# A change to a kernel

A Trainium2 kernel in raw Bass. Each change is traced through the code before it is run; then its result is given, and at the end why.

## The inputs

From the reference program:

~~~python
kernel_name = 'mk_audio_tower_d2_tok_audfeat1024_r4_0099a7'
~~~

The reference program's inputs, by name, type and shape:

~~~text
x: float32 [64, 256, 256]
L0_tok_conv_w: float32 [256, 256, 16]
L0_tok_conv_b: float32 [256]
L0_tok_proj_w: float32 [256, 768]
L0_tok_proj_b: float32 [256]
L0_tok_ln_g: float32 [256]
L0_tok_ln_b: float32 [256]
L0_tok_pos_table: float32 [4096, 256]
L0_attn_time_decay: float32 [256]
L0_attn_time_first: float32 [256]
L0_attn_time_mix_k: float32 [256]
L0_attn_time_mix_v: float32 [256]
L0_attn_time_mix_r: float32 [256]
L0_attn_Wk: float32 [256, 256]
L0_attn_Wv: float32 [256, 256]
L0_attn_Wr: float32 [256, 256]
L0_attn_Wo: float32 [256, 256]
L0_ffn_gate_w: float32 [256, 8]
L0_ffn_gate_b: float32 [8]
L0_ffn_expert_w: float32 [8, 256, 256]
L0_ffn_expert_b: float32 [8, 256]
L1_attn_w_ih_0: float32 [1024, 256]
L1_attn_w_hh_0: float32 [1024, 256]
L1_attn_b_0: float32 [1024]
L1_attn_w_ih_1: float32 [1024, 256]
L1_attn_w_hh_1: float32 [1024, 256]
L1_attn_b_1: float32 [1024]
L1_attn_proj_w: float32 [256, 256]
L1_attn_proj_b: float32 [256]
L1_attn_ln_g: float32 [256]
L1_attn_ln_b: float32 [256]
L1_ffn_w_gate: float32 [704, 256]
L1_ffn_w_up: float32 [704, 256]
L1_ffn_w_down: float32 [256, 704]
~~~

## The kernel

This version passes the check below. Parts that the changes do not touch are left out, as marked.

~~~python
from contextlib import ExitStack
import concourse.bass as bass
from concourse import mybir
F32 = mybir.dt.float32
I32 = mybir.dt.int32
ALU = mybir.AluOpType
ACT = mybir.ActivationFunctionType
AX_X = mybir.AxisListType.X
P = 128
SEQ, T, D = 64, 16, 256
BS = 16
ROWS = SEQ * T
TILES = ROWS // P
DC = D // P
CH = 4
CR = ROWS // CH
CT = CR // P
KQ = 4
G = 2
GR = ROWS // G
GT = GR // P
GS = SEQ // G
TP = T + 1
E = 8
INNER = 704
HALF = INNER // 2
IC = (INNER + P - 1) // P
GB = -(-2 * INNER // 512)
GU = 2 * INNER // P
WP = T - 2
BLK = 16
WN = -(-(GU * D + DC * INNER) // (WP * BLK)) * BLK
EPS = 1e-5
RSQRT_SEED = float(0x5F3759DF)
STICKY = 1.0 - 2.0 ** -23
MAGIC = 2.0 ** 22
def program(nc, a, out):
    with ExitStack() as ctx:
        def sb(name, shape, dt=F32):
            return ctx.enter_context(nc.sbuf_tensor(name, shape, dt))
        def sem(name):
            return ctx.enter_context(nc.semaphore(name))
# ... lines 43 to 70 left out
        lprojw = sb("lprojw", [P, DC, D])
        gatew = sb("gatew", [P, DC, E])
        expb = sb("expb", [E, D])
        wd_t = arena[:, 30848:32384].rearrange("p (c d) -> p c d", c=IC)
        ewm = arena[:, 26016:27104].rearrange("p (c r) -> p c r", c=DC)
        h = sb("h", [P, TILES, D])
        xn = sb("xn", [P, TILES, D])
        ident = sb("ident", [P, P])
        rows = sb("rows", [P, 6, D])
        pos = sb("pos", [P, D])
        gateb = sb("gateb", [P, E])
        cols = sb("cols", [P, 6, DC])
        ewu = sb("ewu", [P, 2, DC])
        lbias = arena[:, 12448:13472].rearrange("p (l m) -> p l m", l=2)
        bst = sb("bst", [P, TILES, 6])
        mv = sb("mv", [P, TILES, 2])
        rs = sb("rs", [P, 4, TILES])
        lg = sb("lg", [P, 3, GT, E])
        lgs = sb("lgs", [P, 3, GT])
        wT = sb("wT", [E, GR])
        ones8 = sb("ones8", [P, 1])
        hT = [sb("h0T", [P, 2, DC, SEQ]), sb("h1T", [P, 2, DC, SEQ])]
        hrow = sb("hrow", [P, 2, P])
        xstep = sb("xstep", [P, 2, DC, SEQ])
        cst = sb("cst", [P, 2, DC * SEQ])
        ff = arena[:, 21920:25440].rearrange("p (a i) -> p a i", a=5)
        ff_steps, ff_silu = ff[:, 3], ff[:, 4]
        ff_scale = arena[:, 25440:25440 + 3 * 2 * INNER // BLK]
        gat = ff[:, 0:2, 0:512]
        act = ff[:, 2:4, 0:512]
        ltmp = arena[:, 24736:25760].rearrange("p (l a b) -> p l a b", l=2, a=4)
        bsc = arena[:, 32384:32768].rearrange("p (a b) -> p a b", a=2)
        ps = ctx.enter_context(nc.psum_tensor("ps", [P, 8, 512], F32))
        yt = comb[:, :, :, :].rearrange("p a b c -> p (a b c)")[:, 0:2048].rearrange("p (c s t) -> p c s t", c=DC, s=SEQ)
        hqt = comb[:, :, :, :].rearrange("p a b c -> p (a b c)")[:, 2048:2048 + IC * P].rearrange("p (c r) -> p c r", c=IC)
        bscf = bsc[:, :, :].rearrange("p a b -> p (a b)")
# ... lines 107 to 109 left out
        xflat = xtp[:, :, :, :].rearrange("p c s t -> p (c s t)")
        wf_tmp, wf_x = xflat[:, 0:WN], xflat[:, WN:2 * WN]
        xtp4 = xflat[:, 0:2048].rearrange("p (j d) -> p j d", j=TILES)
# ... lines 113 to 179 left out
        xq_diff = sem("xq_diff")
# ... lines 181 to 186 left out
        wqt_ready = sem("wqt_ready")
        state_zero = sem("state_zero")
        l_sum = [sem("l0_sum"), sem("l1_sum")]
        l_pre = [sem("l0_pre"), sem("l1_pre")]
        l_act = [sem("l0_act"), sem("l1_act")]
        l_cell = [sem("l0_cell"), sem("l1_cell")]
        cell_part = [sem("l0_cell_part"), sem("l1_cell_part")]
        l_tanh = [sem("l0_tanh"), sem("l1_tanh")]
        l_h = [sem("l0_h"), sem("l1_h")]
        y_copied = sem("y_copied")
        lp_ready = sem("lp_ready")
        lp_bias = sem("lp_bias")
        gelu_ready = sem("gelu_ready")
        xq0_ready = sem("xq0_ready")
        xq_ready = sem("xq_ready")
        xqt_turned = sem("xqt_turned")
        xqt_ready = sem("xqt_ready")
        gu_ready = sem("gu_ready")
        silu_ready = sem("silu_ready")
        gu_used = sem("gu_used")
        hq_ready = sem("hq_ready")
# ... lines 208 to 211 left out
        dve_chain = sem("dve_chain")
        pool_chain = sem("pool_chain")
        act_chain = sem("act_chain")
        def ff_scales(j):
            n = INNER // BLK
            s = (j % 3) * 2 * n
            return ff_scale[:, s:s + n], ff_scale[:, s + n:s + 2 * n]
        def loads(c, q):
            return c // 2 + 1 - (c % 2 == 0 and q == 0)
        def bc(ap, shape):
            return ap.to_broadcast(shape)
        block = ctx.enter_context(nc.Block())
        @block.sync
        def _(sp):
            def load_convw(q):
                sp.dma_start(convw[:, q * 4:q * 4 + 4], a["convw"][:, q * 4:q * 4 + 4]).then_inc(convw_in[q], 16)
# ... lines 228 to 259 left out
            for s in range(2):
                sp.wait_ge(out_done[s], 8 * TILES)
        @block.gpsimd
        def _(pool):
            count = [0]
            def link(ins):
                count[0] += 1
                ins.then_inc(pool_chain, 1)
                pool.wait_ge(pool_chain, count[0])
            link(pool.memset(ident[:], 0.0))
            pool.affine_select(out=ident[:], in_=ident[:], compare_op=ALU.not_equal, fill=1.0, base=0,
                               pattern=[[-1, P]], channel_multiplier=1).then_inc(ident_made, 1)
            pool.memset(xtp[:, :, :, 0:1], 0.0).then_inc(pads_made, 1)
            pool.memset(hT[0][:], 0.0).then_inc(hT_ready[0], 1)
            pool.memset(hT[1][:, 1], 0.0).then_inc(hT_ready[1], 1)
            pool.memset(hT[1][:, 0], 0.0).then_inc(y_copied, 1)
            pool.memset(cst[:], 0.0).then_inc(state_zero, 1)
            def deviations(c):
                pool.wait_ge(mean_ready, c + 1)
                for u in range(4):
                    n = 4 * c + u
                    cc, r0 = u // 2, (u % 2) * P
                    if n >= 4:
                        pool.wait_ge(ss_ready, n - 3)
                    pool.tensor_tensor(
                        dev[:, n % 4], xin[:, c % 2, :, cc, r0:r0 + P],
                        bc(mean[:, c % 2, cc * CR + r0:cc * CR + r0 + P].unsqueeze(1), [P, BS, P]),
                        ALU.subtract).then_inc(dev_ready, 1)
            for c in range(CH):
                deviations(c)
                if c == 1:
                    pool.wait_ge(small_in, NSMALL * 16)
                    pool.tensor_tensor(pos[:], pos[:], rows[:, 2, :], ALU.add).then_inc(pos_ready, 1)
            pool.wait_ge(ss_ready, 4 * CH)
            pool.wait_ge(conv_ready, CH)
# ... lines 295 to 304 left out
            def differences(g):
                pool.wait_ge(xtp_ready, 2 * g + 2)
                if g:
                    pool.wait_ge(mix_ready, 6 * g)
                for cc in range(DC):
                    pool.tensor_tensor(dif[:, cc].rearrange("p (s t) -> p s t", t=T),
                                       xtp[:, cc, g * GS:(g + 1) * GS, 1:TP], xtp[:, cc, g * GS:(g + 1) * GS, 0:T],
                                       ALU.subtract).then_inc(dif_ready, 1)
# ... lines 313 to 321 left out
            def step_input(t, slot):
                for cc in range(DC):
                    ins = pool.tensor_copy(xstep[:, slot, cc], xt[:, cc, bass.ds(t * SEQ, SEQ)])
                ins.then_inc(xstep_ready, 1)
            def keep_state(t, slot):
                pool.wait_ge(hT_ready[1], t + 2)
                pool.tensor_copy(yt[:, :, :, bass.ds(t, 1)], hT[1][:, slot].unsqueeze(3)).then_inc(y_copied, 1)
            pool.wait_ge(xt3_ready, G)
            step_input(0, 0)
# ... lines 331 to 334 left out
            def weights_unit(p):
                pool.wait_ge(ffw_in, 32)
                pool.wait_ge(wq_inv, p + 1)
                pool.tensor_tensor(wf_x.rearrange("p (b k) -> p b k", k=BLK),
                                   w_ff.rearrange("p (b k) -> p b k", k=BLK)[:, bass.ds(p * (WN // BLK), WN // BLK)],
                                   bc(wf_inv.unsqueeze(2), [P, WN // BLK, BLK]), ALU.mult).then_inc(wq_unit, 1)
            def weights_round(p):
                pool.wait_ge(wq_magic, p + 1)
                pool.tensor_tensor(wf_x, wf_x, wf_tmp, ALU.add).then_inc(wq_sum, 1)
                pool.wait_ge(wq_sum, p + 1)
                pool.tensor_tensor(wf_x, wf_x, wf_tmp, ALU.subtract).then_inc(wq_diff, 1)
                pool.wait_ge(ffw_in, 32)
                pool.wait_ge(wq_diff, p + 1)
                pool.tensor_tensor(w_ff.rearrange("p (b k) -> p b k", k=BLK)[:, bass.ds(p * (WN // BLK), WN // BLK)],
                                   wf_x.rearrange("p (b k) -> p b k", k=BLK),
                                   bc(wf_scale[1].unsqueeze(2), [P, WN // BLK, BLK]), ALU.mult).then_inc(wq_ready, 1)
            pool.wait_ge(x_used, 1)
            step_input(2, 0)
# ... lines 353 to 362 left out
                    step_input(w + 2, w % 2)
                weights_unit(w - 1)
                weights_round(w - 1)
                keep_state(w - 1, (w - 1) % 2)
            keep_state(T - 2, 0)
            keep_state(T - 1, 1)
            for j in range(GT, TILES):
                pool.wait_ge(gelu_ready, j + 1)
                pool.tensor_tensor(xn[:, j], xn[:, j], xtp4[:, j], ALU.add).then_inc(skip_added, 1)
            def times_blocks(x, factors, n, ready):
                xb = x.rearrange("p (b k) -> p b k", k=BLK)
                pool.tensor_tensor(xb, xb, bc(factors.unsqueeze(2), [P, n // BLK, BLK]), ALU.mult).then_inc(ready, 1)
            def inner_unit(j):
                pool.wait_ge(hq_inv, j + 1)
                times_blocks(ff[:, j % 3], ff_scales(j)[1], INNER, hq_unit)
            def inner_scaled(j):
                pool.wait_ge(hq_diff, j + 1)
                times_blocks(ff[:, j % 3], ff_scales(j)[0], INNER, hq_ready)
            def residual(j):
                pool.wait_ge(down_copied, j + 1)
                pool.tensor_tensor(res[:, j % 2, 0:D], res[:, j % 2, 0:D], h[:, j], ALU.add).then_inc(res_ready, 1)
            inner_unit(0)
            inner_scaled(0)
            inner_unit(1)
            pool.wait_ge(xq_diff, 1)
            times_blocks(xn[:, GT:TILES].rearrange("p j d -> p (j d)"), bscf[:, 192:192 + GT * D // BLK], GT * D, xq_ready)
            for j in range(2, TILES):
# ... lines 390 to 396 left out
        def _(act_e):
            e = act_e
            NS = [0]
            def small(dst, src):
                NS[0] += 1
                e.dma_start(dst, src).then_inc(small_in, 16)
            e.wait_ge(x_in[0][KQ - 1], 16)
            small(cols[:], a["cols"])
# ... lines 405 to 414 left out
            def keep_conv(c):
                if c == 0:
                    e.wait_ge(small_in, NSMALL * 16)
                if c >= 2:
                    e.wait_ge(proj_ready, c - 1)
                e.wait_ge(conv_ready, c + 1)
                for o in range(DC):
                    e.activation(comb[:, c % 2, o], ps[:, 2 * (c % 2) + o, 0:CR], ACT.Identity,
                                 bias=cols[:, 0, o:o + 1]).then_inc(conv_used, 1)
            def deviation(c):
                e.wait_ge(ss_ready, 4 * c + 4)
                e.activation(comb[:, c % 2, 2:4], ss[:, c % 2], ACT.Sqrt, scale=1.0 / (BS - 1)).then_inc(std_ready, 1)
            def evacuate_xtp(c):
                e.wait_ge(xt1_turned, c + 1)
                if c == 0:
                    e.wait_ge(pads_made, 1)
                for cc in range(DC):
                    ins = e.activation(xtp[:, cc, c * 16:(c + 1) * 16, 1:TP],
                                 ps[:, 4 + c, cc * CR:(cc + 1) * CR].rearrange("p (s t) -> p s t", s=16),
                                 ACT.Identity)
                ins.then_inc(xtp_ready, 1)
# ... lines 436 to 447 left out
            e.wait_ge(act_chain, 1)
            e.activation(ewu[:, 0, :], ewu[:, 0, :], ACT.Exp, scale=-1.0).then_inc(decay_exp, 1)
            evacuate_xtp(0)
            evacuate_xtp(1)
            for g in range(G):
# ... lines 453 to 461 left out
                e.wait_ge(kvr_ready, 3 * g + 3)
                e.activation(er[:], ps[:, 4:6], ACT.Exp, scale=-1.0).then_inc(exp_ready, 1)
                if g == 0:
                    evacuate_xtp(2)
                    evacuate_xtp(3)
            for g in range(G):
                e.wait_ge(xt2_turned, g + 1)
                e.activation(xt[:, :, g * GR:(g + 1) * GR], ps[:, 6:8], ACT.Identity).then_inc(xt2_ready, 1)
                e.wait_ge(logits_max, g + 1)
                e.activation(lg[:, 1], lg[:, 0], ACT.Exp).then_inc(logits_exp, 1)
                e.wait_ge(gates_turned, g + 1)
                e.activation(wT[:], ps[0:E, 5], ACT.Identity).then_inc(wT_ready, 1)
                if g == 0:
                    for n in range(GT * E):
# ... lines 476 to 492 left out
            def lstm_act(l, n):
                e.wait_ge(l_pre[l], n)
                G_, A_ = gat[:, l], act[:, l]
                e.activation(A_[:, 0:256], G_[:, 0:256], ACT.Exp).then_inc(l_act[l], 1)
                e.activation(A_[:, 256:384], G_[:, 256:384], ACT.Tanh).then_inc(l_act[l], 1)
                e.activation(A_[:, 384:512], G_[:, 384:512], ACT.Tanh, scale=0.5).then_inc(l_act[l], 1)
            def lstm_tanh(l, n):
                e.wait_ge(l_cell[l], n)
                e.activation(ltmp[:, l, 3, :], cst[:, l], ACT.Tanh).then_inc(l_tanh[l], 1)
            def keep_turned(l, n, slot):
                e.wait_ge(h_turned[l], n)
                if l == 1:
                    e.wait_ge(y_copied, n)
                e.activation(hT[l][:, slot].rearrange("p c b -> p (c b)"), ps[:, 4 + l, 0:P], ACT.Identity
                             ).then_inc(hT_ready[l], 1)
            def lstm_wave(w, slot):
                lstm_act(0, w + 1)
                lstm_tanh(0, w + 1)
                keep_turned(0, w + 1, slot)
                lstm_act(1, w)
                lstm_tanh(1, w)
# ... lines 514 to 521 left out
            for w in (T - 2, T - 1):
                keep_turned(1, w - 1, w % 2)
                lstm_wave(w, w % 2)
            keep_turned(1, T - 1, 0)
            lstm_act(1, T)
            lstm_tanh(1, T)
            keep_turned(1, T, 1)
            def gelu(g):
                for j in range(GT * g, GT * g + GT):
                    e.wait_ge(lp_bias, j + 1)
                    e.activation(xtp4[:, j], xtp4[:, j], ACT.Gelu).then_inc(gelu_ready, 1)
            gelu(0)
            for n in range(6):
                e.wait_ge(wq_turned, n + 1)
                if n < 3:
                    w = min(4, GU - 4 * n)
                    for cc in range(DC):
                        ins = e.activation(wgu_t[:, cc, 512 * n:512 * n + P * w], ps[:, 4 + cc, 0:P * w], ACT.Identity)
                elif n < 5:
                    i = n - 3
                    ins = e.activation(wd_t[:, 2 * i:2 * i + 2, :].rearrange("p a b -> p (a b)"), ps[:, 4 + i], ACT.Identity)
                else:
                    e.activation(wd_t[:, 4, :], ps[:, 6, 0:D], ACT.Identity).then_inc(wqt_ready, 1)
                    ins = e.activation(wd_t[0:64, 5, :], ps[0:64, 6, D:2 * D], ACT.Identity)
                ins.then_inc(wqt_ready, 1)
            gelu(1)
            def keep_xq(i):
                e.wait_ge(xqt_turned, i + 1)
                e.activation(xt[:, :, 2 * i * P:(2 * i + 2) * P],
                             ps[:, 7 if i == 1 else 6].rearrange("p (c r) -> p c r", c=DC),
                             ACT.Identity).then_inc(xqt_ready, 1)
            def silu(j):
                e.wait_ge(gu_ready, j + 1)
                if j >= 1:
                    e.wait_ge(gu_used, j)
                e.activation(ff_silu, ps[:, GB * (j % 2):GB * (j % 2 + 1)].rearrange("p a b -> p (a b)")[:, 0:INNER],
                             ACT.Silu).then_inc(silu_ready, 1)
            keep_xq(0)
            keep_xq(1)
            silu(0)
            silu(1)
            silu(2)
            for j in range(TILES):
                e.wait_ge(hqt_turned, j + 1)
                if j:
                    e.wait_ge(down_ready, j)
                e.activation(hqt[:, 0:4, :].rearrange("p a b -> p (a b)"), ps[:, 6], ACT.Identity).then_inc(hqt_ready, 1)
                e.activation(hqt[:, 4, :], ps[:, 7, 0:P], ACT.Identity).then_inc(hqt_ready, 1)
                e.activation(hqt[0:64, 5, :], ps[0:64, 7, P:2 * P], ACT.Identity).then_inc(hqt_ready, 1)
                if j + 3 < TILES:
                    silu(j + 3)
                e.wait_ge(down_ready, j + 1)
                if j >= 2:
                    e.wait_ge(out_done[j % 2], 16 * (j // 2))
                e.activation(res[:, j % 2, 0:D], ps[:, 7, D:2 * D], ACT.Identity).then_inc(down_copied, 1)
                if j == 0:
                    keep_xq(2)
                    keep_xq(3)
        @block.vector
        def _(e):
            count = [0]
            def link(ins):
                count[0] += 1
                ins.then_inc(dve_chain, 1)
                e.wait_ge(dve_chain, count[0])
            def stats(src, j0, n):
                for j in range(j0, j0 + n):
                    e.bn_stats(bst[:, j], src(j)).then_inc(dve_chain, 1)
                count[0] += n
                e.wait_ge(dve_chain, count[0])
                for j in range(j0, j0 + n):
                    e.bn_aggr(mv[:, j], bst[:, j]).then_inc(dve_chain, 1)
                count[0] += n
                e.wait_ge(dve_chain, count[0])
            def rsqrt(j0, n):
                v, y, t = rs[:, 0, j0:j0 + n], rs[:, 1, j0:j0 + n], rs[:, 2, j0:j0 + n]
                link(e.tensor_scalar(v, mv[:, j0:j0 + n, 1], EPS, None, ALU.add))
                link(e.tensor_scalar(t.bitcast(I32), v.bitcast(I32), 1, None, ALU.logical_shift_right))
                link(e.tensor_scalar(y.bitcast(I32), t.bitcast(I32), -1.0, RSQRT_SEED, ALU.mult, ALU.add))
                for _ in range(3):
                    link(e.tensor_tensor(t, y, y, ALU.mult))
                    link(e.scalar_tensor_tensor(t, t, -0.5, v, ALU.mult, ALU.mult))
                    link(e.scalar_tensor_tensor(y, t, 1.5, y, ALU.add, ALU.mult))
            def normalize(dst, src, j):
                return e.tensor_scalar(dst, src, mv[:, j, 0:1], rs[:, 1, j:j + 1], ALU.subtract, ALU.mult)
            def layernorm(dst, src, j0, n, done):
                stats(src, j0, n)
                rsqrt(j0, n)
                for j in range(j0, j0 + n):
                    normalize(dst(j), src(j), j).then_inc(done, 1)
            def links(ins, last):
                ins.then_inc(dve_chain, 1)
                count[0] += 1
                if last:
                    e.wait_ge(dve_chain, count[0])
            def affine(src, tmp, gain, dst, offset, j0, n):
                for j in range(j0, j0 + n):
                    links(e.scalar_tensor_tensor(tmp(j), src(j), mv[:, j, 0:1], gain, ALU.subtract, ALU.mult),
                          j == j0 + n - 1)
                for j in range(j0, j0 + n):
                    links(e.scalar_tensor_tensor(dst(j), tmp(j), rs[:, 1, j:j + 1], offset(j), ALU.mult, ALU.add),
                          j == j0 + n - 1)
            def tok_stats(g):
                j0 = GT * g
                if g == 0:
                    e.wait_ge(small_in, NSMALL * 16)
                    e.wait_ge(pos_ready, 1)
                for j in range(j0, j0 + GT):
                    if j % 2 == 0:
                        e.wait_ge(proj_ready, j // 2 + 1)
                    links(e.tensor_tensor(h[:, j], ps[:, 4 + j // 2, (j % 2) * D:(j % 2 + 1) * D], rows[:, 0, :],
                                          ALU.add), j == j0 + GT - 1)
                stats(lambda j: h[:, j], j0, GT)
                rsqrt(j0, GT)
            def tok_rest(g):
                j0, hj, xj = GT * g, (lambda j: h[:, j]), (lambda j: xn[:, j])
                affine(hj, xj, rows[:, 1, :], hj, lambda j: pos[:], j0, GT)
                layernorm(xj, hj, j0, GT, xn1_ready)
            def sums(c):
                for q in range(KQ):
                    e.wait_ge(x_in[c % 2][q], 16 * loads(c, q))
                s = mean[:, c % 2]
                link(e.tensor_reduce(s, xin[:, c % 2].rearrange("p k c r -> p (c r) k"), AX_X, ALU.add))
                e.tensor_scalar(s, s, 1.0 / BS, None, ALU.mult).then_inc(mean_ready, 1)
            def maxima(c):
                if c >= 2:
                    e.wait_ge(proj_ready, c - 1)
                e.tensor_reduce(comb[:, c % 2, 4:6].rearrange("p c r -> p (c r)"),
                                xin[:, c % 2].rearrange("p k c r -> p (c r) k"), AX_X, ALU.max).then_inc(max_ready, 1)
            def square_sums(c):
                for u in range(4):
                    n = 4 * c + u
                    cc, r0 = u // 2, (u % 2) * P
                    if u == 0 and c >= 2:
                        e.wait_ge(std_ready, c - 1)
                    e.wait_ge(sq_ready, n + 1)
                    e.tensor_reduce(ss[:, c % 2, cc, r0:r0 + P], dev[:, n % 4].rearrange("p k r -> p r k"),
                                    AX_X, ALU.add).then_inc(ss_ready, 1)
            def first_chunk():
                def half(i):
                    return xin[:, 0, i * BS // 2:(i + 1) * BS // 2].rearrange("p k c r -> p (c r) k")
# ... lines 663 to 685 left out
            def mixes(g):
                if g:
                    e.wait_ge(kvr_ready, 3 * g)
                e.wait_ge(dif_ready, 2 * g + 2)
                for i, m in enumerate((xk, xv, xr)):
                    for cc in range(DC):
                        d = dif[:, cc].rearrange("p (s t) -> p s t", t=T)
                        x0 = xtp[:, cc, g * GS:(g + 1) * GS, 0:T]
                        e.scalar_tensor_tensor(m[:, cc].rearrange("p (s t) -> p s t", t=T), d,
                                               cols[:, 3 + i, cc:cc + 1], x0, ALU.mult, ALU.add).then_inc(mix_ready, 1)
            def weighted_values(g):
                e.wait_ge(exp_ready, 2 * g + 1)
                e.wait_ge(kvr_ready, 3 * g + 2)
                for cc in range(DC):
                    kk = ek[:, cc].rearrange("p (s t) -> p s t", t=TP)[:, :, 1:TP]
                    e.tensor_tensor(ekv[:, cc].rearrange("p (s t) -> p s t", t=TP)[:, :, 1:TP], kk,
                                    ps[:, 2 + cc].rearrange("p (s t) -> p s t", t=T), ALU.mult).then_inc(ekv_ready, 1)
            def scans(g):
                if g == 0:
                    e.wait_ge(decay_ready, 2)
                    e.wait_ge(pads_made, 3)
                e.wait_ge(ekv_ready, 2 * g + 2)
                for cc in range(DC):
                    links(e.tensor_tensor_scan(sbb[:, cc], ewm[:, cc], ek[:, cc], 0.0, ALU.mult, ALU.add), False)
                    links(e.tensor_tensor_scan(sa[:, cc], ewm[:, cc], ekv[:, cc], 0.0, ALU.mult, ALU.add), False)
# ... lines 711 to 715 left out
                def cur(b, cc):
                    return b[:, cc].rearrange("p (s t) -> p s t", t=TP)[:, :, 1:TP]
                def before(b, cc):
                    return b[:, cc].rearrange("p (s t) -> p s t", t=TP)[:, :, 0:T]
                def flat(b, cc):
                    return b[:, cc].rearrange("p (s t) -> p s t", t=T)
# ... lines 722 to 730 left out
            def add_rows(g):
                for i in range(0, GT, 2):
                    j = GT * g + i
                    links(e.tensor_tensor(h[:, j:j + 2].rearrange("p j d -> p (j d)"),
                                          h[:, j:j + 2].rearrange("p j d -> p (j d)"), ps[:, 6 + i // 2], ALU.add),
                          i == GT - 2)
            def after_wo(g):
                e.wait_ge(wo_ready, g + 1)
                add_rows(g)
                layernorm(lambda j: xn[:, j], lambda j: h[:, j], GT * g, GT, xn2_ready)
# ... lines 741 to 762 left out
            def expert_bias(g):
                e.wait_ge(ebias_ready, g + 1)
                for i in range(0, GT, 2):
                    j = GT * g + i
                    ins = e.tensor_tensor(h[:, j:j + 2].rearrange("p j d -> p (j d)"),
                                          h[:, j:j + 2].rearrange("p j d -> p (j d)"), ps[:, 6 + i // 2], ALU.add)
                    if i == 0:
                        link(ins)
                ins.then_inc(ebias_added, 1)
# ... lines 772 to 786 left out
            def third_norm(j0, n):
                layernorm(lambda j: xn[:, j], lambda j: h[:, j], j0, n, xn3_ready)
            def fp4(x, n, tmp, s, diff):
                nb = n // BLK
                xb = x.rearrange("p (b k) -> p b k", k=BLK)
                tb = tmp.rearrange("p (b k) -> p b k", k=BLK)
                scale, inv = bscf[:, s:s + nb], bscf[:, s + nb:s + 2 * nb]
                link(e.tensor_reduce(scale, xb, AX_X, ALU.max, apply_absolute_value=True))
                link(e.tensor_scalar(scale, scale, 1.0 / 6.0, 1e-12, ALU.mult, ALU.max))
                link(e.reciprocal(inv, scale))
                link(e.tensor_scalar(inv, inv, STICKY, None, ALU.mult))
                link(e.tensor_tensor(xb, xb, bc(inv.unsqueeze(2), [P, nb, BLK]), ALU.mult))
                link(e.tensor_scalar(tmp.bitcast(I32), x.bitcast(I32), 0x7F800000, 0x00400000,
                                     ALU.bitwise_and, ALU.bitwise_or))
                link(e.tensor_scalar(tmp, tmp, 1.5, MAGIC, ALU.max, ALU.mult))
                link(e.tensor_tensor(x, x, tmp, ALU.add))
                e.tensor_tensor(x, x, tmp, ALU.subtract).then_inc(diff, 1)
# ... lines 804 to 824 left out
            e.wait_ge(state_zero, 1)
            def lstm_pre(l, n, bank):
                e.wait_ge(l_sum[l], n)
                e.tensor_tensor(gat[:, l], ps[:, bank], lbias[:, l], ALU.add).then_inc(l_pre[l], 1)
            def lstm_cell(l, n):
                ei, ef, tg, to = (act[:, l, 128 * i:128 * (i + 1)] for i in range(4))
                e.wait_ge(l_act[l], n * 3 - 2)
                e.tensor_tensor(ltmp[:, l, 0], ef, cst[:, l], ALU.mult).then_inc(cell_part[l], 1)
                e.wait_ge(l_act[l], n * 3 - 1)
                e.tensor_tensor(ltmp[:, l, 1], ei, tg, ALU.mult).then_inc(cell_part[l], 1)
                e.wait_ge(cell_part[l], n * 3 - 1)
                e.tensor_tensor(cst[:, l], ltmp[:, l, 0], ltmp[:, l, 1], ALU.add).then_inc(l_cell[l], 1)
                e.wait_ge(l_act[l], n * 3)
                e.tensor_scalar(ltmp[:, l, 2], act[:, l, 384:512], 0.5, 0.5, ALU.mult, ALU.add).then_inc(cell_part[l], 1)
                e.wait_ge(l_tanh[l], n)
                e.wait_ge(cell_part[l], n * 3)
                e.tensor_tensor(hrow[:, l], ltmp[:, l, 2], ltmp[:, l, 3], ALU.mult).then_inc(l_h[l], 1)
            def weights_scale(p):
                xb = w_ff.rearrange("p (b k) -> p b k", k=BLK)[:, bass.ds(p * (WN // BLK), WN // BLK)]
                e.tensor_reduce(wf_scale[0], xb, AX_X, ALU.max, apply_absolute_value=True).then_inc(wq_part, 1)
                e.wait_ge(wq_part, p * 3 + 1)
                if not isinstance(p, int) or p:
                    e.wait_ge(wq_ready, p)
                e.tensor_scalar(wf_scale[1], wf_scale[0], 1.0 / 6.0, 1e-12, ALU.mult, ALU.max).then_inc(wq_part, 1)
                e.wait_ge(wq_part, p * 3 + 2)
                e.reciprocal(wf_inv, wf_scale[1]).then_inc(wq_part, 1)
                e.wait_ge(wq_part, p * 3 + 3)
                e.tensor_scalar(wf_inv, wf_inv, STICKY, None, ALU.mult).then_inc(wq_inv, 1)
            def weights_steps(p):
                e.wait_ge(wq_unit, p + 1)
                e.tensor_scalar(wf_tmp.bitcast(I32), wf_x.bitcast(I32), 0x7F800000, 0x00400000,
                                ALU.bitwise_and, ALU.bitwise_or).then_inc(wq_bits, 1)
                e.wait_ge(wq_bits, p + 1)
                e.tensor_scalar(wf_tmp, wf_tmp, 1.5, MAGIC, ALU.max, ALU.mult).then_inc(wq_magic, 1)
# ... lines 859 to 876 left out
                lstm_pre(1, t, 2 + (t - 1) % 2)
                lstm_cell(1, t)
                if t < WP:
                    weights_scale(t)
            lstm_pre(0, T, 1)
            lstm_cell(0, T)
            for n in (T - 1, T):
                lstm_pre(1, n, 2 + (n - 1) % 2)
                lstm_cell(1, n)
            def projection_bias(g):
                for j in range(GT * g, GT * g + GT):
                    e.wait_ge(lp_ready, j // 2 + 1)
                    e.tensor_tensor(xtp4[:, j], ps[:, j // 2, (j % 2) * D:(j % 2 + 1) * D], rows[:, 3, :],
                                    ALU.add).then_inc(lp_bias, 1)
            def lstm_norm(g):
                j0, xj = GT * g, (lambda j: xn[:, j])
                if g == 0:
                    e.wait_ge(offset_added, 1)
                    for j in range(j0, j0 + GT):
                        e.wait_ge(gelu_ready, j + 1)
                        links(e.tensor_tensor(xn[:, j], xn[:, j], xtp4[:, j], ALU.add), j == j0 + GT - 1)
                else:
                    e.wait_ge(skip_added, GT)
                stats(xj, j0, GT)
                rsqrt(j0, GT)
                affine(xj, lambda j: xtp4[:, j], rows[:, 4, :], lambda j: h[:, j], lambda j: h[:, j], j0, GT)
            def last_stats(g):
                stats(lambda j: h[:, j], GT * g, GT)
                rsqrt(GT * g, GT)
            def last_norm(g):
                j0 = GT * g
                for j in range(j0, j0 + GT):
                    links(normalize(xn[:, j], h[:, j], j), j == j0 + GT - 1)
            def quantise(g):
                j0 = GT * g
                fp4(xn[:, j0:j0 + GT].rearrange("p j d -> p (j d)"), GT * D,
                    xflat[:, j0 * D:(j0 + GT) * D], 192, xq_diff if g else dve_chain)
            def inner_scales(j):
                e.wait_ge(silu_ready, j + 1)
                if j >= 3:
                    e.wait_ge(hqt_turned, j - 2)
                x = ff[:, j % 3]
                e.tensor_tensor(x, ff_silu, ps[:, GB * (j % 2):GB * (j % 2 + 1)].rearrange("p a b -> p (a b)")[:, INNER:2 * INNER],
                                ALU.mult).then_inc(gu_used, 1)
                e.wait_ge(gu_used, j + 1)
                scale, inv = ff_scales(j)
                link(e.tensor_reduce(scale, x.rearrange("p (b k) -> p b k", k=BLK), AX_X, ALU.max,
                                     apply_absolute_value=True))
                link(e.tensor_scalar(scale, scale, 1.0 / 6.0, 1e-12, ALU.mult, ALU.max))
                link(e.reciprocal(inv, scale))
                e.tensor_scalar(inv, inv, STICKY, None, ALU.mult).then_inc(hq_inv, 1)
            def inner_round(j):
                e.wait_ge(hq_unit, j + 1)
                if j:
                    e.wait_ge(hq_diff, j)
                x, steps = ff[:, j % 3], ff_steps
                link(e.tensor_scalar(steps.bitcast(I32), x.bitcast(I32), 0x7F800000, 0x00400000,
                                     ALU.bitwise_and, ALU.bitwise_or))
                link(e.tensor_scalar(steps, steps, 1.5, MAGIC, ALU.max, ALU.mult))
                link(e.tensor_tensor(x, x, steps, ALU.add))
                e.tensor_tensor(x, x, steps, ALU.subtract).then_inc(hq_diff, 1)
            projection_bias(0)
            lstm_norm(0)
            projection_bias(1)
            last_stats(0)
            last_norm(0)
            quantise(0)
            count[0] += 1
            e.wait_ge(dve_chain, count[0])
            xb = xn[:, 0:GT].rearrange("p j (b k) -> p (j b) k", k=BLK)
            e.tensor_tensor(xb, xb, bc(bscf[:, 192:192 + GT * D // BLK].unsqueeze(2), [P, GT * D // BLK, BLK]),
                            ALU.mult).then_inc(xq0_ready, 1)
            e.wait_ge(xq0_ready, 1)
            lstm_norm(1)
            inner_scales(0)
            last_stats(1)
            inner_round(0)
            last_norm(1)
            inner_scales(1)
            quantise(1)
            for j in range(2, TILES):
                inner_scales(j)
                inner_round(j - 1)
            inner_round(TILES - 1)
        @block.tensor
        def _(e):
            def chain(dst, pairs):
                for i, (w, x) in enumerate(pairs):
                    ins = e.matmul(dst, w, x, start=(i == 0), stop=(i == len(pairs) - 1))
                return ins
            def tok(c):
                if c == 0:
                    e.wait_ge(small_in, NSMALL * 16)
                e.wait_ge(conv_used, 2 * c + 2)
                e.wait_ge(max_ready, c + 1)
                e.wait_ge(std_ready, c + 1)
                for i in range(2):
                    ins = chain(ps[:, 4 + c, i * D:(i + 1) * D],
                                [(comb[:, c % 2, k, i * P:(i + 1) * P], projw[:, k]) for k in range(6)])
                ins.then_inc(proj_ready, 1)
            def turn(c):
                if c == 0:
                    e.wait_ge(ident_made, 1)
                e.wait_ge(xn1_ready, 2 * c + 2)
                for cc in range(DC):
                    for i in range(2):
                        ins = e.transpose(ps[:, 4 + c, cc * CR + i * P:cc * CR + (i + 1) * P],
                                          xn[:, 2 * c + i, cc * P:(cc + 1) * P], ident[:])
                ins.then_inc(xt1_turned, 1)
# ... lines 986 to 1008 left out
            def kvr(g):
# ... lines 1010 to 1013 left out
                for i, m in enumerate((xk, xv, xr)):
                    e.wait_ge(mix_ready, 6 * g + 2 * i + 2)
                    if g:
                        if i == 1:
                            e.wait_ge(ekv_ready, 2 * g)
                        else:
                            e.wait_ge(exp_ready, 2 * g - 1 if i == 0 else 2 * g)
                    for o in range(DC):
                        ins = chain(ps[:, 2 * i + o],
                                    [(attw[:, i, cc, o * P:(o + 1) * P], m[:, cc]) for cc in range(DC)])
                    ins.then_inc(kvr_ready, 1)
            def wo(g):
                e.wait_ge(rw_ready, g + 1)
                if g == 0:
                    e.wait_ge(xtp_ready, CH)
                else:
                    e.wait_ge(ebias_added, g)
                for i in range(GT):
                    ins = chain(ps[:, 6 + i // 2, (i % 2) * D:(i % 2 + 1) * D],
                                [(rw[:, cc, i * P:(i + 1) * P], attw[:, 3, cc]) for cc in range(DC)])
                ins.then_inc(wo_ready, 1)
            def turn_group(g, done):
                for cc in range(DC):
                    for i in range(GT):
                        ins = e.transpose(ps[:, 6 + cc, i * P:(i + 1) * P],
                                          xn[:, GT * g + i, cc * P:(cc + 1) * P], ident[:])
                ins.then_inc(done, 1)
            def experts_of(g, n):
                i, ep = n // (E // 2), n % (E // 2)
                j = GT * g + i
                if g and n < 4:
                    e.wait_ge(expert_used[0], GT * E // 2 - 3 + n)
                elif n >= 4:
                    e.wait_ge(expert_used[g], n - 3)
                chain(ps[:, ep],
                      [(xt[:, cc, j * P:(j + 1) * P],
                        experts[:, cc, 2 * ep:2 * ep + 2].rearrange("p e d -> p (e d)")) for cc in range(DC)]
                      ).then_inc(expert_ready, 1)
# ... lines 1052 to 1099 left out
            def turn_weights():
                e.wait_ge(wq_ready, WP)
                for n in range(3):
                    if n:
                        e.wait_ge(wqt_ready, n)
                    for cc in range(DC):
                        for i in range(min(4, GU - 4 * n)):
                            ins = e.transpose(ps[:, 4 + cc, i * P:(i + 1) * P], w_gu[:, 4 * n + i, cc * P:(cc + 1) * P], ident[:])
                    ins.then_inc(wq_turned, 1)
                e.wait_ge(wqt_ready, 3)
                for i in range(3):
                    for k in range(2):
                        ic = 2 * i + k
                        w = min(P, INNER - ic * P)
                        for c in range(DC):
                            ins = e.transpose(ps[0:w, 4 + i, k * D + c * P:k * D + (c + 1) * P],
                                              w_dn[:, c, ic * P:ic * P + w], ident[:])
                    ins.then_inc(wq_turned, 1)
            def products(bank, w, src, start, stop):
                for cc in range(DC):
                    for u in range(DC):
                        ins = e.matmul(ps[u * SEQ:(u + 1) * SEQ, bank], src[:, cc], lstm_w[:, w, cc, u],
                                       start=(start and cc == 0), stop=(stop and cc == DC - 1))
                return ins
            def input_part(t, slot):
                e.wait_ge(xstep_ready, t + 1)
                products(slot, 0, xstep[:, slot], True, False).then_inc(x_used, 1)
            def recurrent0(t, slot):
                e.wait_ge(hT_ready[0], t + 1)
                products(slot, 1, hT[0][:, 1 - slot], False, True).then_inc(l_sum[0], 1)
            def layer1(t, slot):
                e.wait_ge(hT_ready[0], t + 2)
                products(2 + slot, 2, hT[0][:, slot], True, False)
                e.wait_ge(hT_ready[1], t + 1)
                products(2 + slot, 3, hT[1][:, 1 - slot], False, True).then_inc(l_sum[1], 1)
            def turn_state(l, n):
                e.wait_ge(l_h[l], n)
                e.transpose(ps[:, 4 + l, 0:P], hrow[:, l], ident[:]).then_inc(h_turned[l], 1)
# ... lines 1138 to 1153 left out
                recurrent0(t, t % 2)
                turn_state(1, t - 1)
                layer1(t - 1, (t - 1) % 2)
                turn_state(0, t + 1)
                if t + 1 < T:
                    input_part(t + 1, (t + 1) % 2)
            turn_state(1, T - 1)
            layer1(T - 1, 1)
            turn_state(1, T)
            e.wait_ge(y_copied, T + 1)
            for j in range(TILES):
                ins = chain(ps[:, j // 2, (j % 2) * D:(j % 2 + 1) * D],
                            [(yt[:, cc, 8 * j:8 * j + 8, :].rearrange("p s t -> p (s t)"), lprojw[:, cc])
                             for cc in range(DC)])
                if j % 2:
                    ins.then_inc(lp_ready, 1)
            turn_weights()
            def turn_xq(i):
                if i < 2:
                    e.wait_ge(xq0_ready, 1)
                else:
                    e.wait_ge(xq_ready, 1)
                    e.wait_ge(xqt_ready, i)
                for cc in range(DC):
                    for k in range(2):
                        ins = e.transpose(ps[:, 7 if i == 1 else 6, cc * D + k * P:cc * D + (k + 1) * P],
                                          xn[:, 2 * i + k, cc * P:(cc + 1) * P], ident[:])
                ins.then_inc(xqt_turned, 1)
            def gate_up(j):
                if j % 2 == 0:
                    e.wait_ge(xqt_ready, j // 2 + 1)
                if j >= 2:
                    e.wait_ge(gu_used, j - 1)
                for b in range(GB):
                    n = min(512, 2 * INNER - 512 * b)
                    ins = chain(ps[:, GB * (j % 2) + b, 0:n],
                                [(xt[:, cc, j * P:(j + 1) * P], wgu_t[:, cc, 512 * b:512 * b + n]) for cc in range(DC)])
                ins.then_inc(gu_ready, 1)
            e.wait_ge(wqt_ready, 7)
            turn_xq(0)
            turn_xq(1)
            gate_up(0)
            gate_up(1)
            gate_up(2)
            for j in range(TILES):
                e.wait_ge(hq_ready, j + 1)
                if j == 0:
                    e.wait_ge(xqt_ready, 2)
                else:
                    e.wait_ge(hqt_ready, 3 * j)
                    if j == 1:
                        e.wait_ge(xqt_ready, TILES // 2)
                for ic in range(IC):
                    w = min(P, INNER - ic * P)
# ... lines 1208 to 1215 left out
                pairs = [(hqt[0:min(P, INNER - ic * P), ic], wd_t[0:min(P, INNER - ic * P), ic]) for ic in range(IC)]
                chain(ps[:, 7, D:2 * D], pairs).then_inc(down_ready, 1)
                if j == 0:
                    turn_xq(2)
                    turn_xq(3)
NSMALL = 20
def kernel(**inputs):
# ... lines 1223 to 1226 left out
    def halves(w):
        return w.reshape(w.shape[0] // P, P, w.shape[1]).transpose(1, 0, 2)
    def column(v):
        return v.reshape(-1, P).T
    def gates_by_half(w):
        return w.reshape(P, DC, 4, DC, P).transpose(0, 1, 3, 2, 4).reshape(P, DC, DC, 4 * P)
# ... lines 1233 to 1262 left out
    aps = {k: nc.dram_tensor("in_" + k, v.shape, mybir.dt.from_np(v.dtype), kind="ExternalInput").ap() for k, v in arrays.items()}
    out = nc.dram_tensor("out", (TILES, P, D), F32, kind="ExternalOutput").ap()
# ... lines 1265 to 1268 left out
~~~

## The check

Each version is built for the chip and then run in the instruction-level simulator with its race detector on. The run must end, and the outputs must be finite and agree with the reference within bounds. A version can fail by a data race, a semaphore race, a deadlock, NaN or inf, wrong values, a read of memory that it has not written, or a refusal by the build. The simulator fills memory that was never written with NaN and refuses most reads of bytes that still belong to an earlier tile.

## Change 1, to the kernel above

~~~diff
--- before.py
+++ after.py
@@ -88,7 +88,7 @@
         lg = sb("lg", [P, 3, GT, E])
         lgs = sb("lgs", [P, 3, GT])
         wT = sb("wT", [E, GR])
-        ones8 = sb("ones8", [P, 1])
+        ones = sb("ones", [1, P])
         hT = [sb("h0T", [P, 2, DC, SEQ]), sb("h1T", [P, 2, DC, SEQ])]
         hrow = sb("hrow", [P, 2, P])
         xstep = sb("xstep", [P, 2, DC, SEQ])
@@ -195,7 +195,12 @@
         l_h = [sem("l0_h"), sem("l1_h")]
         y_copied = sem("y_copied")
         lp_ready = sem("lp_ready")
-        lp_bias = sem("lp_bias")
+        ones_made = sem("ones_made")
+        skip_scales = sem("skip_scales")
+        skip_normed = sem("skip_normed")
+        residual_added = sem("residual_added")
+        last_scales = sem("last_scales")
+        last_normed = sem("last_normed")
         gelu_ready = sem("gelu_ready")
         xq0_ready = sem("xq0_ready")
         xq_ready = sem("xq_ready")
@@ -274,6 +279,7 @@
             pool.memset(hT[1][:, 1], 0.0).then_inc(hT_ready[1], 1)
             pool.memset(hT[1][:, 0], 0.0).then_inc(y_copied, 1)
             pool.memset(cst[:], 0.0).then_inc(state_zero, 1)
+            pool.memset(ones[:], 1.0).then_inc(ones_made, 1)
             def deviations(c):
                 pool.wait_ge(mean_ready, c + 1)
                 for u in range(4):
@@ -369,6 +375,10 @@
             for j in range(GT, TILES):
                 pool.wait_ge(gelu_ready, j + 1)
                 pool.tensor_tensor(xn[:, j], xn[:, j], xtp4[:, j], ALU.add).then_inc(skip_added, 1)
+            for j in range(GT, TILES):
+                pool.wait_ge(skip_normed, j - GT + 1)
+                link(pool.tensor_tensor(xtp4[:, j], xtp4[:, j], rows[:, 4, :], ALU.mult))
+                pool.tensor_tensor(h[:, j], h[:, j], xtp4[:, j], ALU.add).then_inc(residual_added, 1)
             def times_blocks(x, factors, n, ready):
                 xb = x.rearrange("p (b k) -> p b k", k=BLK)
                 pool.tensor_tensor(xb, xb, bc(factors.unsqueeze(2), [P, n // BLK, BLK]), ALU.mult).then_inc(ready, 1)
@@ -528,9 +538,12 @@
             keep_turned(1, T, 1)
             def gelu(g):
                 for j in range(GT * g, GT * g + GT):
-                    e.wait_ge(lp_bias, j + 1)
-                    e.activation(xtp4[:, j], xtp4[:, j], ACT.Gelu).then_inc(gelu_ready, 1)
+                    e.wait_ge(lp_ready, j + 1)
+                    bank = 6 + j // 2 if j < GT else j // 2 - 2
+                    e.activation(xtp4[:, j], ps[:, bank, (j % 2) * D:(j % 2 + 1) * D], ACT.Gelu).then_inc(gelu_ready, 1)
             gelu(0)
+            gelu(1)
+            e.activation(lgs[:, 0], lgs[:, 1], ACT.Silu)
             for n in range(6):
                 e.wait_ge(wq_turned, n + 1)
                 if n < 3:
@@ -541,10 +554,9 @@
                     i = n - 3
                     ins = e.activation(wd_t[:, 2 * i:2 * i + 2, :].rearrange("p a b -> p (a b)"), ps[:, 4 + i], ACT.Identity)
                 else:
-                    e.activation(wd_t[:, 4, :], ps[:, 6, 0:D], ACT.Identity).then_inc(wqt_ready, 1)
-                    ins = e.activation(wd_t[0:64, 5, :], ps[0:64, 6, D:2 * D], ACT.Identity)
+                    e.activation(wd_t[:, 4, :], ps[:, 2, 0:D], ACT.Identity).then_inc(wqt_ready, 1)
+                    ins = e.activation(wd_t[0:64, 5, :], ps[0:64, 2, D:2 * D], ACT.Identity)
                 ins.then_inc(wqt_ready, 1)
-            gelu(1)
             def keep_xq(i):
                 e.wait_ge(xqt_turned, i + 1)
                 e.activation(xt[:, :, 2 * i * P:(2 * i + 2) * P],
@@ -558,8 +570,16 @@
                              ACT.Silu).then_inc(silu_ready, 1)
             keep_xq(0)
             keep_xq(1)
+            e.wait_ge(skip_scales, 1)
+            for j in range(GT, TILES):
+                e.activation(xtp4[:, j], xn[:, j], ACT.Identity, bias=rs[:, 3, j:j + 1], scale=rs[:, 1, j:j + 1]
+                             ).then_inc(skip_normed, 1)
             silu(0)
             silu(1)
+            e.wait_ge(last_scales, 1)
+            for j in range(GT, TILES):
+                e.activation(xn[:, j], h[:, j], ACT.Identity, bias=rs[:, 3, j:j + 1], scale=rs[:, 1, j:j + 1]
+                             ).then_inc(last_normed, 1)
             silu(2)
             for j in range(TILES):
                 e.wait_ge(hqt_turned, j + 1)
@@ -883,11 +903,9 @@
             for n in (T - 1, T):
                 lstm_pre(1, n, 2 + (n - 1) % 2)
                 lstm_cell(1, n)
-            def projection_bias(g):
-                for j in range(GT * g, GT * g + GT):
-                    e.wait_ge(lp_ready, j // 2 + 1)
-                    e.tensor_tensor(xtp4[:, j], ps[:, j // 2, (j % 2) * D:(j % 2 + 1) * D], rows[:, 3, :],
-                                    ALU.add).then_inc(lp_bias, 1)
+            def shift(done):
+                e.scalar_tensor_tensor(rs[:, 3, GT:TILES], mv[:, GT:TILES, 0], -1.0, rs[:, 1, GT:TILES], ALU.mult,
+                                       ALU.mult).then_inc(done, 1)
             def lstm_norm(g):
                 j0, xj = GT * g, (lambda j: xn[:, j])
                 if g == 0:
@@ -899,18 +917,18 @@
                     e.wait_ge(skip_added, GT)
                 stats(xj, j0, GT)
                 rsqrt(j0, GT)
+                if g:
+                    shift(skip_scales)
+                    return
                 affine(xj, lambda j: xtp4[:, j], rows[:, 4, :], lambda j: h[:, j], lambda j: h[:, j], j0, GT)
             def last_stats(g):
                 stats(lambda j: h[:, j], GT * g, GT)
                 rsqrt(GT * g, GT)
-            def last_norm(g):
-                j0 = GT * g
-                for j in range(j0, j0 + GT):
-                    links(normalize(xn[:, j], h[:, j], j), j == j0 + GT - 1)
-            def quantise(g):
-                j0 = GT * g
-                fp4(xn[:, j0:j0 + GT].rearrange("p j d -> p (j d)"), GT * D,
-                    xflat[:, j0 * D:(j0 + GT) * D], 192, xq_diff if g else dve_chain)
+            def last_norm(j0, n):
+                for j in range(j0, j0 + n):
+                    links(normalize(xn[:, j], h[:, j], j), j == j0 + n - 1)
+            def quantise(j0, n, s, diff):
+                fp4(xn[:, j0:j0 + n].rearrange("p j d -> p (j d)"), n * D, xflat[:, j0 * D:(j0 + n) * D], s, diff)
             def inner_scales(j):
                 e.wait_ge(silu_ready, j + 1)
                 if j >= 3:
@@ -935,25 +953,27 @@
                 link(e.tensor_scalar(steps, steps, 1.5, MAGIC, ALU.max, ALU.mult))
                 link(e.tensor_tensor(x, x, steps, ALU.add))
                 e.tensor_tensor(x, x, steps, ALU.subtract).then_inc(hq_diff, 1)
-            projection_bias(0)
             lstm_norm(0)
-            projection_bias(1)
             last_stats(0)
-            last_norm(0)
-            quantise(0)
-            count[0] += 1
-            e.wait_ge(dve_chain, count[0])
-            xb = xn[:, 0:GT].rearrange("p j (b k) -> p (j b) k", k=BLK)
-            e.tensor_tensor(xb, xb, bc(bscf[:, 192:192 + GT * D // BLK].unsqueeze(2), [P, GT * D // BLK, BLK]),
-                            ALU.mult).then_inc(xq0_ready, 1)
-            e.wait_ge(xq0_ready, 1)
+            last_norm(0, GT)
+            for i in range(2):
+                s = 192 + 64 * i
+                quantise(2 * i, 2, s, dve_chain)
+                count[0] += 1
+                e.wait_ge(dve_chain, count[0])
+                xb = xn[:, 2 * i:2 * i + 2].rearrange("p j (b k) -> p (j b) k", k=BLK)
+                e.tensor_tensor(xb, xb, bc(bscf[:, s:s + 2 * D // BLK].unsqueeze(2), [P, 2 * D // BLK, BLK]),
+                                ALU.mult).then_inc(xq0_ready, 1)
+            e.wait_ge(xq0_ready, 2)
             lstm_norm(1)
             inner_scales(0)
+            e.wait_ge(residual_added, GT)
             last_stats(1)
+            shift(last_scales)
             inner_round(0)
-            last_norm(1)
             inner_scales(1)
-            quantise(1)
+            e.wait_ge(last_normed, GT)
+            quantise(GT, GT, 192, xq_diff)
             for j in range(2, TILES):
                 inner_scales(j)
                 inner_round(j - 1)
@@ -1112,7 +1132,7 @@
                         ic = 2 * i + k
                         w = min(P, INNER - ic * P)
                         for c in range(DC):
-                            ins = e.transpose(ps[0:w, 4 + i, k * D + c * P:k * D + (c + 1) * P],
+                            ins = e.transpose(ps[0:w, 4 + i if i < 2 else 2, k * D + c * P:k * D + (c + 1) * P],
                                               w_dn[:, c, ic * P:ic * P + w], ident[:])
                     ins.then_inc(wq_turned, 1)
             def products(bank, w, src, start, stop):
@@ -1160,17 +1180,24 @@
             turn_state(1, T - 1)
             layer1(T - 1, 1)
             turn_state(1, T)
+            def projection_bias(j):
+                bank = 6 + j // 2 if j < GT else j // 2 - 2
+                dst = ps[:, bank, (j % 2) * D:(j % 2 + 1) * D]
+                e.matmul(dst, ones[:], rows[0:1, 3, :], start=True, stop=False)
+                return dst
+            e.wait_ge(ones_made, 1)
+            first = projection_bias(0)
             e.wait_ge(y_copied, T + 1)
             for j in range(TILES):
-                ins = chain(ps[:, j // 2, (j % 2) * D:(j % 2 + 1) * D],
-                            [(yt[:, cc, 8 * j:8 * j + 8, :].rearrange("p s t -> p (s t)"), lprojw[:, cc])
-                             for cc in range(DC)])
-                if j % 2:
-                    ins.then_inc(lp_ready, 1)
+                dst = projection_bias(j) if j else first
+                for cc in range(DC):
+                    ins = e.matmul(dst, yt[:, cc, 8 * j:8 * j + 8, :].rearrange("p s t -> p (s t)"), lprojw[:, cc],
+                                   start=False, stop=(cc == DC - 1))
+                ins.then_inc(lp_ready, 1)
             turn_weights()
             def turn_xq(i):
                 if i < 2:
-                    e.wait_ge(xq0_ready, 1)
+                    e.wait_ge(xq0_ready, i + 1)
                 else:
                     e.wait_ge(xq_ready, 1)
                     e.wait_ge(xqt_ready, i)
@@ -1191,9 +1218,9 @@
                 ins.then_inc(gu_ready, 1)
             e.wait_ge(wqt_ready, 7)
             turn_xq(0)
-            turn_xq(1)
             gate_up(0)
             gate_up(1)
+            turn_xq(1)
             gate_up(2)
             for j in range(TILES):
                 e.wait_ge(hq_ready, j + 1)
~~~

### Trace

1. The hunks in order.
- `ones8` [P,1] becomes `ones` [1,P].
- `lp_bias` goes. `ones_made`, `skip_scales`, `skip_normed`, `residual_added`, `last_scales` and `last_normed` come.
- Pool sets `ones`, and gains a loop over tiles 4..7 on `xtp4` and `h`.
- ACT `gelu` reads PSUM banks 6, 7, 0, 1 after `lp_ready >= j + 1`. `gelu(1)` moves up and a Silu on `lgs` is added.
- The last weight bank moves from 6 to 2 in both the transposes and the copies.
- ACT takes over two normalisations through `rs[:, 3]`.
- DVE loses `projection_bias`, gains `shift`, and splits `quantise` of tiles 0..3 into two.
- PE adds the bias by a one-row matmul and increments `lp_ready` per tile. `xq0_ready` counts to 2, and `turn_xq(1)` moves after `gate_up(1)`.

2. `ones`: is it written before PE reads it? `pool.memset(ones[:], 1.0).then_inc(ones_made, 1)` is met by `e.wait_ge(ones_made, 1)`. Operands `ones[:]` [1,128] and `rows[0:1, 3, :]` [1,256] both start at partition 0, giving a [128,256] output. PE waited for `small_in` in `tok(0)`, so `rows` is loaded. The operands are legal. Per partition the tensor itself grows by 512 - 4 = 508 bytes. No printed line uses `ones8`.

3. Bias accumulation: tile 0 opens bank 6 with `start=True`, then continues with `start=False` after `y_copied >= 17`. Does anything clear its bits in between? The only intervening instruction is the wait. Tile 1 then starts in the same bank and clears the bits, not the data, after tile 0's last matmul. The sums stay right: bias plus two products for each tile.

4. Banks 0 and 1 for tiles 4..7: the last LSTM readers are `lstm_pre(0, ...)`, which precede `l_h[0]` = 16, awaited by `turn_state(0, 16)`. Bank 2 was last read by `lstm_pre(1, 15, 2)`, before `l_h[1]` = 16. Bank 2 is written by the third `wd` transposes and copied by ACT. `e.wait_ge(wqt_ready, 7)` stands before `gate_up(0)` writes banks 0..2. That reuse is ordered.

5. Gelu against the projection. The old code had `if j % 2: ins.then_inc(lp_ready, 1)`, so a reader began only after both halves of a bank were complete. The new line is `ins.then_inc(lp_ready, 1)` on every tile. Tile 0: bank 6, columns 0:256, `lp_ready` = 1. ACT passes `e.wait_ge(lp_ready, 1)` and reads `ps[:, 6, 0:256]` on 128 partitions. PE goes on without a wait to tile 1: `bank = 6 + 1 // 2 = 6`, columns 256:512, all 128 partitions. Does any wait hold PE until the gelu is over? Between tile 0's last matmul and tile 1's three there is none. `gelu_ready` is awaited by Pool and DVE, not by PE here. Thus an ACT read and a PE write are unordered in one bank and in all four quadrants.

6. Do disjoint columns make this harmless? The Trainium skill's page "PSUM — Partial Sum Buffer" says otherwise: two engines on the same bank and quadrant at once raise `PSUM_COLLISION`, with disjoint columns too, and colliding readers mostly get wrong data. The same pattern returns for tiles 2/3 in bank 7, 4/5 in bank 0 and 6/7 in bank 1. For tile 7 the read of tile 6 in bank 1 can meet the matmuls of tile 7.

7. Is the overlap real in time? Tile 1 has three fp32 matmuls of 256 columns issued back to back, and the gelu starts on tile 0's completion. By the Trainium skill's page "ScalarE: Activation LUTs", 256 elements alone take about 213 ns beyond a fixed cost near 186 ns. A table load may delay the first gelu, but later pairs repeat the chance.

8. Scratch aliasing: `xtp4[:, 0]` covers `xflat` 0:256, inside `wf_tmp` 0:304. The last Pool use precedes the last `keep_state`, whose `y_copied` = 17 gates the PE matmuls, then `lp_ready` gates ACT. The new writer inherits that gate.

9. Skip path, tiles 4..7: DVE waits for `skip_added` 4, then `shift(skip_scales)` follows linked `rsqrt` steps. ACT waits for `skip_scales` and rewrites `xtp4[:, j]` only after Pool's adds finished. Pool waits for `skip_normed` 1..4, multiplies under `link`, and adds to `h`. DVE waits for `residual_added` 4 before `last_stats(1)` rewrites `mv` and `rs`, so ACT's first reads of `rs` are over. The second set is read after `last_scales`, and `quantise` waits for `last_normed` 4. Closed.

10. Scale space: halves at s = 192 and 256 with nb = 32 occupy 192:256 and 256:320. The later call with nb = 64 occupies 192:320 of 384. It fits.

11. Could the new order hang? PE's `turn_xq(0)` needs `xq0_ready` 1, `gate_up(0)` needs `xqt_ready` 1, and `gate_up(1)` needs nothing new. `turn_xq(1)` needs `xq0_ready` 2, which DVE gives before `lstm_norm(1)`. ACT then passes `keep_xq(1)`, `skip_scales`, `silu(0)`, and `silu(1)` after `gu_used` 1 from `inner_scales(0)`. DVE needs `residual_added`, fed by ACT work before `silu(0)`. `last_scales` precedes `inner_round(0)`, whose `hq_unit` comes from Pool. No cycle.

12. The Silu on `lgs` writes a value with no later printed reader. The writer of `lgs[:, 1]` is in the left-out softmax, so nothing is claimed there.

13. Weighing: values, order of waits and space show no fault in the printed lines. The fault met first would be step 5, ACT reading one half of bank 6 while PE writes the other. The remaining doubt is whether the detector judges PSUM by bank or by bytes. The forecast is a PSUM bank conflict between `gelu` and the next tile's projection.

Verdict before the run: it fails with a data race (chance of passing: 27 in 100).

### Result

The version failed with a data race.

~~~text
PsumBankConflict: PSUM bank conflict (core 0): Activation READ(ps) and the earlier PE WRITE(ps) both use PSUM bank 6, partitions 0-31, and nothing orders them: the earlier instruction is PE instruction #782 and engine Activation is only synchronized with PE instructions through #779.
Prior Instruction I-3022 :  PE Matmult out=[dt.float32@ps_set+3328:[[4096, 128], [1, 256]]] in=[dt.float32@lprojw_set+256:[[512, 128], [1, 256]], dt.float32@comb_set+1152:[[3072, 128], [1, 128]]] start_tensor_calc=False stop_tensor_calc=True tile_size=(128, 128) tile_position=(0, 0)  update:S[lp_ready]++1
Current Instruction I-840 : ACT Activation wait:S[lp_ready]>=1 out=[dt.float32@xtp_set:[[2176, 128], [1, 256]]] in=[dt.float32@ps_set+3072:[[4096, 128], [1, 256]], 0, 1, 0] func=ActivationFunctionType.Gelu  update:S[gelu_ready]++1
~~~

## Trying a fix

Step 5 found it. Gelu I-840 passes `lp_ready` >= 1 after tile 0 (PE #779) and reads bank 6, columns 0:256; I-3022 (#782) finishes tile 1 at offset 3328 = 6 * 512 + 256. Each gelu must await its bank's second tile, so `gelu`'s wait is rounded up.

~~~diff
--- before.py
+++ after.py
@@ -539,5 +539,5 @@
             def gelu(g):
                 for j in range(GT * g, GT * g + GT):
-                    e.wait_ge(lp_ready, j + 1)
+                    e.wait_ge(lp_ready, j // 2 * 2 + 2)
                     bank = 6 + j // 2 if j < GT else j // 2 - 2
                     e.activation(xtp4[:, j], ps[:, bank, (j % 2) * D:(j % 2 + 1) * D], ACT.Gelu).then_inc(gelu_ready, 1)
~~~

The waits become 2, 2, 4, 4, 6, 6, 8, 8; PE gives eight increments without waiting for a gelu, so none can hang. Each bank pair is complete before ACT reads it. Later PE writes to banks 6, 7, 0 and 1 follow `wqt_ready` 7, which ACT gives after both gelu groups. The later normalisation handshakes trace cleanly; what remains is a fault hidden behind this one, likely in left-out lines. Chance of passing: 86 in 100.

The patched version passed the check.

The pass confirms that the bank conflict is gone and that no further fault shows in the checker's terms; the patched version was not run on a chip. The patch cures the fault: every gelu now starts after both tiles of its bank are written. It gives up the overlap of an even tile's gelu with its partner's matmuls, an overlap inside one bank that was itself the fault. The per-tile increments and the rest of the change stay.

## Why change 1 failed

The rule, stated in the message and in the Trainium skill's PSUM page, goes by bank and partitions, so disjoint columns do not help. Before the change the increment stood under `if j % 2:`, and its reader waited for `j // 2 + 1`, so both halves were complete. A chip could be harmed as well, where the two accesses overlap in time: that page measured a TensorE write against a ScalarE read on one bank and quadrant as `PSUM_COLLISION`, with mostly wrong data for colliding readers.

The trace in hindsight. The forecast was right, and steps 5 and 6 decided it: the missing order, and the bank rule applied despite disjoint columns. The result settles step 13's doubt whether the detector "judges PSUM by bank or by bytes": it reports a bank and a range of partitions for disjoint columns. The pass of the patched version, which changes only that wait, agrees with steps 9 to 11 finding no further fault in the checker's terms. Step 12 left the writer of `lgs[:, 1]` open, because it lies in left-out lines.

To carry over. When a semaphore is changed from one increment per PSUM bank to one per tile and two tiles share a bank and a 32-partition quadrant, check that the read on another engine is still ordered against every matmul there: either the reader waits for the last of them, or the later matmuls wait for the reader. Disjoint columns do not replace that order.
